# A change to a kernel

A Trainium2 kernel in raw Bass. Each change is traced through the code before it is run; then its result is given, and at the end why.

## The inputs

From the reference program:

~~~python
kernel_name = 'mk_conv_attn_hybrid_d4_conv_nchw512_r4_16571d'
~~~

The reference program's inputs, by name, type and shape:

~~~text
x: float32 [16, 128, 16, 16]
L0_conv_memory: float32 [256, 128]
L1_conv_w1: float32 [384, 128]
L1_conv_b1: float32 [384]
L1_conv_wa: float32 [128, 128]
L1_conv_ba: float32 [128]
L1_conv_wb: float32 [384, 128]
L1_conv_bb: float32 [384]
L1_conv_w2: float32 [128, 128]
L1_conv_b2: float32 [128]
L2_attn_wq: float32 [128, 128]
L2_attn_wk: float32 [128, 128]
L2_attn_wv: float32 [128, 128]
L2_attn_wo: float32 [128, 16]
L2_ffn_gate_w: float32 [16, 128]
L2_ffn_wg: float32 [16, 512, 128]
L2_ffn_wu: float32 [16, 512, 128]
L2_ffn_wd: float32 [16, 128, 512]
L2_ffn_swg: float32 [256, 128]
L2_ffn_swu: float32 [256, 128]
L2_ffn_swd: float32 [128, 256]
L3_attn_w_qkv: float32 [384, 128]
L3_attn_w_out: float32 [128, 128]
L3_ffn_W_router: float32 [128, 8]
L3_ffn_W1: float32 [8, 128, 512]
L3_ffn_b1: float32 [8, 512]
L3_ffn_W2: float32 [8, 512, 128]
L3_ffn_b2: float32 [8, 128]
~~~

## The kernel

This version passes the check below. Parts that the changes do not touch are left out, as marked.

~~~python
from contextlib import ExitStack
import concourse.bass as bass
from concourse import mybir
import numpy as np
F32 = mybir.dt.float32
BF16 = mybir.dt.bfloat16
I32 = mybir.dt.int32
U32 = mybir.dt.uint32
ALU = mybir.AluOpType
ACT = mybir.ActivationFunctionType
AX = mybir.AxisListType
P = 128
C = 128
B, HH, WW = 16, 16, 16
T = HH * WW
NT = B * T // P
MEM = 256
NH, HD = 8, 16
# ... lines 19 to 21 left out
BH = B * NH
# ... lines 23 to 63 left out
def prepare_and_first_norm(nc, top, x, memory, keep):
    with ExitStack() as ctx:
# ... lines 66 to 86 left out
        def _(pool):
            pool.memset(keep.ident[:], 0.0).then_inc(const_ready, 1)
# ... lines 89 to 91 left out
            pool.affine_select(out=keep.ident[:], in_=keep.ident[:], compare_op=ALU.not_equal, fill=1.0,
# ... lines 93 to 127 left out
        def _(pe):
            pe.wait_ge(const_ready, 6)
            pe.wait_ge(mem_step, 2)
            for m in range(2):
                last = pe.transpose(ps_mem[:, m * P:(m + 1) * P], mem_rows[:, m, :], keep.ident[:])
# ... lines 133 to 148 left out
def norm_vector(dve, g, keep, eps=1e-5):
# ... lines 150 to 179 left out
def memory_lookup(nc, top, memory, xs_dram, keep):
    with ExitStack() as ctx:
# ... lines 182 to 189 left out
        row = s.sb("row", [P, 2, 2, C])
# ... lines 191 to 193 left out
        ps_row = [s.ps(f"ps_row{i}", [P, 512]) for i in range(2)]
# ... lines 195 to 231 left out
        def _(pe):
# ... lines 233 to 242 left out
            def turn(b, u, early):
# ... lines 244 to 246 left out
                for h in range(2):
                    last = pe.transpose(ps_row[u][:, h * P:(h + 1) * P], rowm[:, u, h, :], keep.ident[:])
# ... lines 249 to 252 left out
        def _(pool):
            def gather(b, u, early):
# ... lines 255 to 258 left out
                for h in range(2):
                    pool.indirect_dma_start(row[:, u, h, :], None, memory,
# ... lines 261 to 270 left out
        def _(dve):
# ... lines 272 to 297 left out
            def mask(b, u, early):
                dve.wait_ge(hit_ready, b + 1)
                for h in range(2):
# ... lines 301 to 303 left out
                    dve.tensor_scalar(rowm[:, u, h, :], row[:, u, h, :], hit[:, u, h:h + 1], None,
                                      ALU.mult).then_inc(masked, 1)
            def add(b, u, early):
                dve.wait_ge(turned, b + 1)
                dve.tensor_tensor(keep.xc[:, b, :], keep.xc[:, b, :], ps_row[u][:, 0:T], ALU.add).then_inc(added, 1)
# ... lines 309 to 464 left out
def shifted_convolution(nc, top, xs_dram, keep):
    with ExitStack() as ctx:
# ... lines 467 to 506 left out
        def _(act):
            def copy(b, u, early):
# ... lines 509 to 511 left out
                act.activation(both[:, u, 0:4, :], ps_both[u][:, 0, :].rearrange("p (a b) -> p a b", b=C), ACT.Copy).then_inc(copied, 1)
                act.activation(both[:, u, 4, :], ps_both[u][:, 1, 0:C], ACT.Copy).then_inc(copied, 1)
            def store(b, u, early):
                act.wait_ge(turned, b + 1)
                act.activation(keep.t[:, bass.ds(2 * b, 2), :], ps_t[u][:, 0:T].rearrange("p (a b) -> p a b", b=C),
                               ACT.Copy).then_inc(stored, 1)
            lagged(act, B, 2, [(6, store), (2, copy)])
        @block.tensor
        def _(pe):
# ... lines 521 to 536 left out
            def turn(b, u, early):
# ... lines 538 to 540 left out
                for h in range(2):
                    last = pe.transpose(ps_t[u][:, h * P:(h + 1) * P], xnew[:, u, h, :], keep.ident[:])
# ... lines 543 to 545 left out
    def __init__(self, s, keep, name, first=0, end=NT, eps=1e-5):
        self.keep, self.first, self.end, self.eps = keep, first, end, eps
# ... lines 548 to 568 left out
def soft_projections(nc, top, wqkv, wo, q_dram, keep):
    NG = 3 * NH
    with ExitStack() as ctx:
# ... lines 572 to 576 left out
        wod = s.sb("r_wod", [P, NH, HD])
# ... lines 578 to 618 left out
        def _(pool):
# ... lines 620 to 622 left out
            pool.tensor_copy(wod[:], wos[:, None, :].to_broadcast([P, NH, HD])).then_inc(spread, 1)
            pool.wait_ge(spread, 3)
            for n, (v, pat) in enumerate(((wod[:], [0, HD]), (keep.head8[:], None))):
                more = [pat] if pat else []
                pool.affine_select(out=v, in_=v, compare_op=ALU.is_ge, fill=0.0, base=0,
                                   pattern=[[-HD, NH]] + more, channel_multiplier=1).then_inc(spread, 1)
            pool.wait_ge(spread, 5)
            for n, (v, pat) in enumerate(((wod[:], [0, HD]), (keep.head8[:], None))):
                more = [pat] if pat else []
                pool.affine_select(out=v, in_=v, compare_op=ALU.is_ge, fill=0.0, base=HD - 1,
                                   pattern=[[HD, NH]] + more, channel_multiplier=-1).then_inc(spread, 1)
# ... lines 634 to 640 left out
        def _(act):
# ... lines 642 to 651 left out
            def unpack(j, u, early):
                act.wait_ge(soft_turned, j + 1)
                act.activation(q_t[:, bass.ds(j * P, P)], ps_t[u][:, 0:P], ACT.Copy).then_inc(unpacked, 1)
                act.activation(keep.k_t[:, bass.ds(j * P, P)], ps_t[u][:, P:2 * P], ACT.Copy).then_inc(unpacked, 1)
                if not early:
                    act.wait_ge(mixed, j - 1)
                act.activation(vt[:, u, :], ps_t[u][:, 2 * P:3 * P], ACT.Copy).then_inc(unpacked, 1)
            norm_of.root(act)
            act.wait_ge(norm_of.ready, 1)
            lagged(act, NT, 2, [(8, unpack), (5, exp), (0, norm)])
        @block.vector
        def _(dve):
            def x_out(j, u, early):
                dve.wait_ge(turned, j + 1)
                if not early:
                    dve.wait_ge(projected, j - 1)
                dve.tensor_copy(xt[:, u, :], ps_x[u][:, 0:P]).then_inc(xt_ready, 1)
            def find_peak(j, u, early):
                dve.wait_ge(projected, j + 1)
                if not early:
                    dve.wait_ge(centred, j - 1)
                dve.tensor_reduce(peak[:, u, :], ps_q[u][:, 0:3 * C].rearrange("p (g d) -> p g d", d=HD),
                                  AX.X, ALU.max).then_inc(peaked, 1)
            def centre(j, u, early):
                dve.wait_ge(peaked, j + 1)
                if not early:
                    dve.wait_ge(exped, j - 1)
                dve.tensor_tensor(e[:, u], ps_q[u][:, 0:3 * C].rearrange("p (g d) -> p g d", d=HD),
                                  peak[:, u, :, None].to_broadcast([P, NG, HD]), ALU.subtract).then_inc(centred, 1)
            def add_up(j, u, early):
                dve.wait_ge(exped, j + 1)
                if not early:
                    dve.wait_ge(inverted, j - 1)
                dve.tensor_reduce(total[:, u, :], ex[:, u], AX.X, ALU.add).then_inc(summed, 1)
            def invert(j, u, early):
                dve.wait_ge(summed, j + 1)
                if not early:
                    dve.wait_ge(softened, j - 1)
                dve.reciprocal(inv[:, u, :], total[:, u, :]).then_inc(inverted, 1)
            def v_out(j, u, early):
                dve.wait_ge(mixed, j + 1)
                dve.tensor_copy(keep.vp[:, j, :, 0:HD], ps_v[u][:, 0:C].rearrange("p (h d) -> p h d", d=HD)).then_inc(v_ready, 1)
            norm_of.collect(dve)
            norm_of.finish(dve)
            dve.wait_ge(spread, 7)
            lagged(dve, NT, 2, [(6, add_up), (4, find_peak), (6, invert), (4, centre), (10, v_out), (2, x_out)])
        @block.tensor
        def _(pe):
            def turn(j, u, early):
                pe.wait_ge(normed, j + 1)
                if not early:
                    pe.wait_ge(xt_ready, j - 1)
                pe.transpose(ps_x[u][:, 0:P], xn[:, u, :], keep.ident[:]).then_inc(turned, 1)
            def project(j, u, early):
                pe.wait_ge(xt_ready, j + 1)
                if not early:
                    pe.wait_ge(centred, j - 1)
                pe.matmul(ps_q[u][:, 0:3 * C], xt[:, u, :], w[:], start=True, stop=True).then_inc(projected, 1)
            def turn_soft(j, u, early):
                pe.wait_ge(softened, j + 1)
                if not early:
                    pe.wait_ge(unpacked, 3 * (j - 1))
                for n in range(3):
                    last = pe.transpose(ps_t[u][:, n * P:(n + 1) * P], soft[:, u, n * NH:(n + 1) * NH, :], keep.ident[:])
                last.then_inc(soft_turned, 1)
            def mix(j, u, early):
                pe.wait_ge(unpacked, 3 * j + 3)
                if not early:
                    pe.wait_ge(v_ready, j - 1)
                pe.matmul(ps_v[u][:, 0:C], vt[:, u, :], wod[:], start=True, stop=True).then_inc(mixed, 1)
            pe.wait_ge(w_in, 32)
            pe.wait_ge(spread, 7)
            lagged(pe, NT, 2, [(9, mix), (7, turn_soft), (3, project), (1, turn)])
QUARTER = 64
GROUP = 4
NGROUP = T // GROUP
PER_Q = QUARTER // GROUP
ZR = 3
QX = 3
PAIRS = B // 2
PRIORS = 3
SUM_ROWS = 32
HEADS = P // SUM_ROWS
SETS = 2 * NH // HEADS
def rosa_attention(nc, top, q_dram, keep):
# ... lines 737 to 742 stand in the diff
        prior = s.sb("a_prior", [P, PRIORS, T])
        y = s.sb("a_y", [P, 2, T + 1])
        z = s.sb("a_z", [P, ZR, GROUP, T])
        peak = s.sb("a_peak", [P, 2, GROUP])
        bias = s.sb("a_bias", [P, 2, GROUP])
        os = s.sb("a_os", [P, SETS, 2, QUARTER])
        inv = s.sb("a_inv", [P, 2, 2, NH])
        o = s.sb("a_o", [P, 2, NH, HD])
        iota_i = held[3][:, 0:2, :].rearrange("p a b -> p (a b)").bitcast(I32)
        ps_row = [s.ps(f"a_ps_row{i}", [P, 2, 512]) for i in range(2)]
        ps_back = [s.ps(f"a_ps_back{i}", [P, 512]) for i in range(2)]
        ps_score = s.ps("a_ps_score", [P, 512])
        ps_o = s.ps("a_ps_o", [P, 512])
        iota_ready = s.sem("a_iota_ready")
        q_loaded = [s.sem(f"a_q_loaded{i}") for i in range(4)]
        cleared = s.sem("a_cleared")
        qx_dve = s.sem("a_qx_dve")
        qx_pool = s.sem("a_qx_pool")
        scored = s.sem("a_scored")
        score_held = s.sem("a_score_held")
        row_turned = s.sem("a_row_turned")
        prior_ready = s.sem("a_prior_ready")
        scanned = s.sem("a_scanned")
        peaked = s.sem("a_peaked")
        bias_ready = s.sem("a_bias_ready")
        exped = s.sem("a_exped")
        back_turned = s.sem("a_back_turned")
        back_act = s.sem("a_back_act")
        back_dve = s.sem("a_back_dve")
        summed = s.sem("a_summed")
        drained = s.sem("a_drained")
        o_turned = s.sem("a_o_turned")
        inverted = s.sem("a_inverted")
        scaled = s.sem("a_scaled")
        added = s.sem("a_added")
        counted = s.sem("a_counted")
        block = ctx.enter_context(nc.Block())
        place = [[0], [1], [2, 3], [0, 1]]
        chunks = [1, 1, 2, 2]
        units = [(None, 0, b, (0,)) for b in range(B)]
        for i in range(PER_Q):
            units += [(i, 1, b, (0,)) for b in range(B) if 14 * b // B == i]
            units += [(i, 2, b, (0, 1)) for b in range(B // 2) if 1 + 3 * b // 2 == i]
        for i in range(PER_Q):
            units += [(PER_Q + i, 2, b, (0, 1)) for b in range(B // 2, B) if 3 * (b - B // 2) // 2 == i]
            units += [(PER_Q + i, 3, b, (0,)) for b in range(B) if 3 + 11 * b // B == i]
        for i in range(PER_Q):
            units += [(2 * PER_Q + i, 3, b, (1,)) for b in range(B) if 3 + 11 * b // B == i]
        U = len(units)
        assert U == 5 * B
        items = [(n, k) for n in range(U) for k in units[n][3]]
        item_no = {item: no for no, item in enumerate(items)}
        def by_dve(n):
            return units[n][0] is None or units[n][0] < PER_Q
        dve_units = sum(by_dve(n) for n in range(U))
        def wait_spread(eng, n):
            if by_dve(n):
                eng.wait_ge(qx_dve, n + 1)
            else:
                eng.wait_ge(qx_pool, n - dve_units + 1)
        def units_at(g):
            return [n for n in range(U) if units[n][0] == g]
        def items_before(q):
            return sum(units[n][0] is None or units[n][0] < PER_Q * q for n, _ in items)
        def score_buffer(no):
            return ps_score if no >= items_before(2) or no % 2 == 0 else ps_row[0][:, 1]
        def spread(eng, n, done):
            if n >= QX:
                eng.wait_ge(scored, item_no[n - QX, units[n - QX][3][-1]] + 1)
            eng.wait_ge(q_loaded[n % 4], 16 * (n // 4 + 1))
            eng.tensor_tensor(qx[:, n % QX], q_in[:, n % 4, :, None].to_broadcast([P, QUARTER, NH]),
                              keep.head8[:, None, :].to_broadcast([P, QUARTER, NH]), ALU.mult).then_inc(done, 1)
        back_no = {}
        for g in range(NGROUP):
            for k in range(chunks[g // PER_Q]):
                back_no[g, k] = len(back_no)
        def before(no):
            return (no + 1) // 2, no // 2
        def sums_at(g):
            q, i = divmod(g, PER_Q)
            return [(q - 1, i - 2)] if q >= 1 and 2 <= i < 2 + PAIRS else []
        def sum_buffer(q, m):
            return ps_score if q >= 2 and m % 2 else ps_o
        def turn_buffer(q, m):
            return ps_back[m % 2] if q == 3 else sum_buffer(q, m)
        last_sums = [(3, m) for m in range(PAIRS)]
        @block.tensor
        def _(pe):
            def score(n, k):
                _, q, b, _ = units[n]
                no = item_no[n, k]
                wait_spread(pe, n)
                if no >= items_before(2):
                    pe.wait_ge(score_held, no)
                elif no >= 2:
                    pe.wait_ge(score_held, no - 1)
                pe.matmul(score_buffer(no)[:], keep.k_t[:, (2 * b + k) * P:(2 * b + k + 1) * P],
                          qx[:, n % QX], start=True, stop=True).then_inc(scored, 1)
            def turn_rows(g):
                q = g // PER_Q
                pe.wait_ge(score_held, items_before(q))
                if g >= 2:
                    pe.wait_ge(scanned, GROUP * (g - 1))
# ... lines 846 to 853 stand in the diff
                pe.wait_ge(exped, GROUP * (g + 1))
                for k in range(chunks[q]):
                    no = back_no[g, k]
                    if no >= 2:
                        a, d = before(no - 1)
                        if no % 2 == 0:
                            pe.wait_ge(back_act, a)
                        else:
                            pe.wait_ge(back_dve, d)
                    for i in range(GROUP):
                        last = pe.transpose(ps_back[no % 2][:, i * P:(i + 1) * P],
                                            z[:, g % ZR, i, k * P:(k + 1) * P], keep.ident[:])
                    last.then_inc(back_turned, 1)
            def weigh(q, m):
                n = PAIRS * q + m
                if m == 0:
                    a, d = before(back_no[PER_Q * q + PER_Q - 1, chunks[q] - 1] + 1)
                    pe.wait_ge(back_act, a)
                    pe.wait_ge(back_dve, d)
                if q == 3 and m >= 2:
                    pe.wait_ge(drained, n - 1)
                elif n > 2 * PAIRS:
                    pe.wait_ge(scaled, n - 1)
                elif n:
                    pe.wait_ge(scaled, n)
                ps_sum = sum_buffer(q, m)
                for i in range(2):
                    b = 2 * m + i
                    for set_of in range(NH // HEADS):
                        at = (NH // HEADS * i + set_of) * QUARTER
                        for k in range(chunks[q]):
                            for j in range(HEADS):
                                h = HEADS * set_of + j
# ... lines 887 to 893 stand in the diff
                rows = QUARTER * (q % 2 + 1)
                pe.wait_ge(drained, n + 1)
                if q == 3 and m >= 2:
                    pe.wait_ge(scaled, n - 1)
                for i in range(SETS):
                    last = pe.transpose(turn_buffer(q, m)[0:rows, i * P:(i + 1) * P],
                                        os[:, i].rearrange("p a t -> p (a t)")[:, 0:rows], keep.ident[:])
                last.then_inc(o_turned, 1)
            for n in range(B):
                score(n, 0)
            turn_rows(0)
            for g in range(NGROUP):
                beside = [(n, k) for n in units_at(g) for k in units[n][3]]
                if g + 1 < NGROUP:
                    turn_rows(g + 1)
                for q, m in sums_at(g):
                    weigh(q, m)
                for item in beside[:2]:
                    score(*item)
                if g >= 1:
                    turn_back(g - 1)
                for q, m in sums_at(g):
                    turn_sums(q, m)
                for item in beside[2:]:
                    score(*item)
            turn_back(NGROUP - 1)
            for q, m in last_sums:
                weigh(q, m)
                if m:
                    turn_sums(q, m - 1)
            turn_sums(3, PAIRS - 1)
        @block.scalar
        def _(act):
            def hold(n, k):
                _, q, b, _ = units[n]
                no = item_no[n, k]
# ... lines 930 to 946 stand in the diff
                    act.wait_ge(o_turned, PAIRS * q + m)
                act.activation(os[:, :, q % 2, :],
                               sum_buffer(q, m)[:, 0:SETS * QUARTER].rearrange("p (n t) -> p n t", t=QUARTER),
                               ACT.Copy).then_inc(drained, 1)
            def exp(g):
                act.wait_ge(bias_ready, g + 1)
                for i in range(GROUP):
                    n = GROUP * g + i + 1
                    act.activation(z[:, g % ZR, i, 0:n], z[:, g % ZR, i, 0:n], ACT.Exp, bias=bias[:, g % 2, i:i + 1],
                                   scale=10.0).then_inc(exped, 1)
            for n in range(B):
                hold(n, 0)
            act.wait_ge(cleared, 3)
            for g in range(NGROUP):
                if g >= 2:
                    back(g - 2)
                for q, m in sums_at(g):
                    drain(q, m)
                for n in units_at(g):
                    for k in units[n][3]:
                        hold(n, k)
                exp(g)
            back(NGROUP - 2)
            back(NGROUP - 1)
            for q, m in last_sums:
                drain(q, m)
        @block.vector
        def _(dve):
            def scan(r):
                g, i = divmod(r, GROUP)
                nk = chunks[g // PER_Q]
                if i == 0:
                    dve.wait_ge(row_turned, g + 1)
                if r == 0:
                    dve.wait_ge(cleared, 3)
                else:
                    dve.wait_ge(scanned, r)
                if r >= 2:
                    dve.wait_ge(peaked, r - 1)
                at = i * nk * P
                dve.scalar_tensor_tensor(y[:, r % 2, 1:r + 2], y[:, (r + 1) % 2, 0:r + 1], 1.0,
                                         ps_row[g % 2][:, at // 512, at % 512:at % 512 + r + 1],
                                         ALU.add, ALU.mult).then_inc(scanned, 1)
            def add_prior(r):
                g, i = divmod(r, GROUP)
                if i == 0 and g >= ZR:
                    dve.wait_ge(back_turned, back_no[g - ZR, chunks[(g - ZR) // PER_Q] - 1] + 1)
                if i == 0 and g >= 2:
                    dve.wait_ge(exped, GROUP * (g - 1))
                dve.wait_ge(prior_ready, r + 1)
                dve.wait_ge(scanned, r + 1)
                dve.tensor_tensor_reduce(z[:, g % ZR, i, 0:r + 1], y[:, r % 2, 1:r + 2], prior[:, r % PRIORS, 0:r + 1],
                                         1.0, -3.0e38, ALU.add, ALU.max, peak[:, g % 2, i:i + 1]).then_inc(peaked, 1)
            def back(g):
                q = g // PER_Q
                for k in range(chunks[q]):
# ... lines 1003 to 1011 stand in the diff
                sums = turn_buffer(q, m)[rows, :].rearrange("p (i h d) -> p i h d", i=2, d=SUM_ROWS)
                dve.wait_ge(o_turned, n + 1)
                dve.reciprocal(inv[rows, n % 2], sums[:, :, :, HD]).then_inc(inverted, 1)
                dve.wait_ge(inverted, n + 1)
                if n:
                    dve.wait_ge(added, n)
                dve.tensor_tensor(o[rows], sums[:, :, :, 0:HD],
                                  inv[rows, n % 2, :, :, None].to_broadcast([QUARTER, 2, NH, HD]), ALU.mult).then_inc(scaled, 1)
            def count(q, m):
                if q % 2 == 0:
                    return
                dve.wait_ge(added, PAIRS * q + m + 1)
                for b in (2 * m, 2 * m + 1):
                    j = 2 * b + q // 2
                    dve.bn_stats(keep.tbn[:, j, :], keep.t[:, j, :]).then_inc(counted, 1)
            for n in range(B):
                spread(dve, n, qx_dve)
            for n in units_at(0):
                spread(dve, n, qx_dve)
            for g in range(NGROUP):
                for i in range(GROUP):
                    scan(GROUP * g + i)
                    if g or i:
                        add_prior(GROUP * g + i - 1)
                    if i == 0 and g:
                        dve.wait_ge(peaked, GROUP * g)
                        dve.tensor_scalar(bias[:, (g - 1) % 2, :], peak[:, (g - 1) % 2, :], -10.0, None, ALU.mult).then_inc(bias_ready, 1)
                    if i == 2:
                        for q, m in (sums_at(g - 1) if g else []):
                            scale(q, m)
                if g >= 2:
                    back(g - 2)
                for q, m in (sums_at(g - 3) if g >= 3 else []):
                    count(q, m)
                for n in units_at(g + 1):
                    if by_dve(n):
                        spread(dve, n, qx_dve)
            add_prior(T - 1)
            dve.wait_ge(peaked, T)
            dve.tensor_scalar(bias[:, (NGROUP - 1) % 2, :], peak[:, (NGROUP - 1) % 2, :], -10.0, None, ALU.mult).then_inc(bias_ready, 1)
            back(NGROUP - 2)
            back(NGROUP - 1)
            for q, m in last_sums:
                scale(q, m)
                if m:
                    count(q, m - 1)
            count(3, PAIRS - 1)
        @block.sync
        def _(sp):
            for n in range(U):
                _, q, b, _ = units[n]
                if n >= 4:
                    wait_spread(sp, n - 4)
                at = T * b + QUARTER * q
                sp.dma_start(q_in[:, n % 4, :], q_dram[:, at:at + QUARTER]).then_inc(q_loaded[n % 4], 16)
        @block.gpsimd
        def _(pool):
            def position(r):
                if r >= PRIORS:
                    pool.wait_ge(peaked, r - PRIORS + 1)
                pool.tensor_scalar(prior[:, r % PRIORS, 0:r + 1], iota[:, 0:r + 1], 1.0 / (r + 1), None, ALU.mult).then_inc(prior_ready, 1)
            def add(q, m):
                n = PAIRS * q + m
                rows = slice(QUARTER * (q % 2), QUARTER * (q % 2) + QUARTER)
                pool.wait_ge(prior_ready, priors)
                pool.wait_ge(qx_pool, expanded)
                pool.wait_ge(scaled, n + 1)
                j = 4 * m + q // 2
                at = keep.t[rows, j:j + 3:2, :].rearrange("p i (h d) -> p i h d", d=HD)
                pool.tensor_tensor(at, at, o[rows], ALU.add).then_inc(added, 1)
            pool.memset(z[:].rearrange("p a b c -> p (a b c)"), 0.0).then_inc(cleared, 1)
            pool.memset(y[:].rearrange("p a b -> p (a b)"), 0.0).then_inc(cleared, 1)
            pool.iota(iota_i, pattern=[[1, T]], base=0, channel_multiplier=0).then_inc(iota_ready, 1)
            pool.wait_ge(iota_ready, 1)
            pool.tensor_copy(iota[:], iota_i).then_inc(iota_ready, 1)
            pool.wait_ge(iota_ready, 2)
            pool.memset(bias[:].rearrange("p a b -> p (a b)"), 0.0).then_inc(cleared, 1)
            for r in range(GROUP):
                position(r)
            for g in range(NGROUP):
                if g + 1 < NGROUP:
                    for i in range(GROUP):
                        position(GROUP * (g + 1) + i)
# ... lines 1095 to 1097 left out
                priors = min(GROUP * (g + 2), T)
# ... lines 1099 to 1133 left out
def route(nc, top, m, router, loads, xn, keep):
    E, N = m.n, NT * m.n
    name = m.name
    with ExitStack() as ctx:
# ... lines 1138 to 1151 left out
        at = sb("at", [P, NT])
# ... lines 1153 to 1159 left out
        before = sb("before", [P, P])
# ... lines 1161 to 1207 left out
        def _(pe):
            def turn(n):
# ... lines 1210 to 1212 left out
                for i in range(LOT):
                    last = pe.transpose(ps_x[n % 2][:, i * P:(i + 1) * P], xn[0][:, LOT * n + i, 0:C], keep.ident[:])
# ... lines 1215 to 1233 left out
        def _(dve):
# ... lines 1235 to 1256 left out
            then(dve.tensor_reduce(at[:], lg[:], AX.X, ALU.max))
            then(dve.tensor_tensor(lg[:], lg[:], over(at), ALU.subtract))
            dve.wait_ge(exped, 1)
            then(dve.tensor_reduce(at[:], lg[:], AX.X, ALU.add))
            then(dve.reciprocal(inv[:], at[:]))
# ... lines 1262 to 1271 left out
            if not m.swiglu:
                then(dve.tensor_tensor(at[:], m.weight[:, 0, :], m.weight[:, 1, :], ALU.add))
                then(dve.reciprocal(inv[:], at[:]))
# ... lines 1275 to 1307 left out
def dispatch(nc, top, m, xs_dram, xn, shared, keep):
    with ExitStack() as ctx:
# ... lines 1310 to 1346 left out
        def _(act):
            def stage(j, u, early):
                if not early:
                    act.wait_ge(turned, j - 1)
                act.activation(xs[:, u, :], xn[0][:, j, 0:C], ACT.Copy).then_inc(staged, 1)
# ... lines 1352 to 1356 left out
            def h_out(j, u, early):
# ... lines 1358 to 1360 left out
                act.activation(ht[:, u], ps_h[u][:, 0:H].rearrange("p (a b) -> p a b", b=P), ACT.Copy).then_inc(ht_ready, 1)
# ... lines 1362 to 1379 left out
        def _(pe):
            def turn(j, u, early):
# ... lines 1382 to 1384 left out
                pe.transpose(ps_x[u][:, 0:P], xs[:, u, :], keep.ident[:]).then_inc(turned, 1)
# ... lines 1386 to 1390 left out
            def turn_h(j, u, early):
# ... lines 1392 to 1394 left out
                for k in range(HC):
                    last = pe.transpose(ps_h[u][:, k * P:(k + 1) * P], hid[:, u, k * P:(k + 1) * P], keep.ident[:])
# ... lines 1397 to 1408 left out
def experts(nc, top, m, xs_dram, ys_dram, keep):
    name, M = m.name, m.tiles
    with ExitStack() as ctx:
# ... lines 1412 to 1448 left out
        def _(pool):
# ... lines 1450 to 1454 left out
            def place(j, u, early):
# ... lines 1456 to 1462 left out
            else:
                weights_in(pool)
                lagged(pool, M, XR, [(0, place), (6, store)])
# ... lines 1466 to 1468 left out
        def _(pe):
            def turn(j, u, early):
# ... lines 1471 to 1473 left out
                pe.transpose(ps_x[u % 2][:, 0:P], xin[:, u, 0:C], keep.ident[:]).then_inc(turned, 1)
# ... lines 1475 to 1495 left out
        def _(act):
            def place(j, u, early):
# ... lines 1498 to 1500 left out
                act.activation(w_up[0][:, u % 2, :], m.up[0][:, e, :], ACT.Copy).then_inc(placed[0], 1)
                if again(j, 4):
                    act.wait_ge(downed, j - 3)
                act.activation(w_down[:, u % 4], m.down[:, e], ACT.Copy).then_inc(down_placed, 1)
# ... lines 1505 to 1510 left out
            lagged(act, M, XR, ([(3, silu)] if m.swiglu else []) + [(1, place)])
        @block.vector
        def _(dve):
# ... lines 1514 to 1518 left out
            def place(j, u, early):
# ... lines 1520 to 1546 left out
            lagged(dve, M, XR, [(5, y_out), (1, x_out)] + ([(1, place)] if m.swiglu else []) + [(3, hidden)])
# ... lines 1548 to 1551 left out
def combine(nc, top, m, ys_dram, keep, tiles=NT, out=None):
    name = m.name
    with ExitStack() as ctx:
# ... lines 1555 to 1599 left out
        def _(pe):
            for b in range(B):
# ... lines 1602 to 1604 left out
                for h in range(2):
                    last = pe.transpose(ps_t[b % 4][:, h * P:(h + 1) * P], keep.t[:, 2 * b + h, :], keep.ident[:])
                last.then_inc(turned, 1)
        @block.scalar
        def _(act):
            def copy(b, u, early):
# ... lines 1611 to 1613 left out
                act.activation(image[:, u, :], ps_t[u][:, 0:T], ACT.Copy).then_inc(copied, 1)
# ... lines 1615 to 1639 left out
def causal_attention(nc, top, wqk, wv, wout, m, ys_dram, keep):
    with ExitStack() as ctx:
# ... lines 1642 to 1651 left out
        kx = s.sb("c_kx", [P, 2, NH, T])
        vx = s.sb("c_vx", [P, 2, 2, NH, HD + 1])
# ... lines 1654 to 1656 left out
        inv = s.sb("c_inv", [P, 2, 2 * NH])
        on = s.sb("c_on", [P, 2, 2 * NH, HD])
# ... lines 1659 to 1665 left out
        (w_in, const, normed, turned, xt_ready, qk_done, v_done, qk_out, v_out, kx_ready, scored, peaked, centred,
         exped, e_turned, back_act, back_dve, weighed, inverted, o_ready, o_turned, ot_ready, y_done, added) = (
            s.sem("c_" + x) for x in ("w_in", "const", "normed", "turned", "xt_ready", "qk_done", "v_done", "qk_out",
                                      "v_out", "kx_ready", "scored", "peaked", "centred", "exped", "e_turned",
                                      "back_act", "back_dve", "weighed", "inverted", "o_ready", "o_turned",
# ... lines 1671 to 1692 left out
        def _(pool):
            pool.tensor_copy(ident_b[:], keep.ident[:]).then_inc(const, 1)
# ... lines 1695 to 1703 left out
            def spread(b, i, u, early):
# ... lines 1705 to 1707 left out
                pool.tensor_tensor(kx[:, u], k_[:, u, None, :].to_broadcast([P, NH, T]),
                                   keep.head8[:, :, None].to_broadcast([P, NH, T]), ALU.mult).then_inc(kx_ready, 1)
            timetable(pool, [(4, False, spread)])
        @block.scalar
        def _(act):
# ... lines 1713 to 1721 left out
            def qk(b, i, u, early):
# ... lines 1723 to 1726 left out
                act.activation(q[:, u, :], ps_qk[:, 0:T], ACT.Copy).then_inc(qk_out, 1)
                act.activation(k_[:, u, :], ps_qk[:, T:2 * T], ACT.Copy).then_inc(qk_out, 1)
# ... lines 1729 to 1731 left out
            def back(b, i, u, early):
                if i % 2 == 0:
# ... lines 1734 to 1738 left out
                    act.activation(pt[:, 0, :], ps_t[0][:], ACT.Copy).then_inc(back_act, 1)
            def ot_out(b, i, u, early):
# ... lines 1741 to 1743 left out
                act.activation(ot[:, u].rearrange("p a b -> p (a b)"), ps_x[:, 0:T], ACT.Copy).then_inc(ot_ready, 1)
# ... lines 1745 to 1751 left out
        def _(dve):
# ... lines 1753 to 1774 left out
            def back(b, i, u, early):
                if i % 2 == 1:
# ... lines 1777 to 1779 left out
                    dve.tensor_copy(pt[:, 1, :], ps_t[1][:]).then_inc(back_dve, 1)
            def o_norm(b, i, u, early):
                sums = ps_o[:, 0:2 * NH * (HD + 1)].rearrange("p (g d) -> p g d", d=HD + 1)
# ... lines 1783 to 1787 left out
                dve.tensor_tensor(on[:, u], sums[:, :, 0:HD], inv[:, u, :, None].to_broadcast([P, 2 * NH, HD]), ALU.mult).then_inc(o_ready, 1)
# ... lines 1789 to 1819 left out
        def _(pe):
            def turn_x(b, i, u, early):
# ... lines 1822 to 1827 left out
                for h in range(2):
                    last = pe.transpose(ps_x[:, h * P:(h + 1) * P], xn[:, u, h, :], keep.ident[:])
# ... lines 1830 to 1853 left out
            def turn_e(b, i, u, early):
                pe.wait_ge(exped, UN * b + i + 1)
                if not early or UN * b + i >= 2:
                    pe.wait_ge(back_act if i % 2 == 0 else back_dve, 3 * b + i // 2)
                for n in range(4):
                    last = pe.transpose(ps_t[i % 2][:, n * P:(n + 1) * P], e[:, i % 3, n * P:(n + 1) * P], keep.ident[:])
                last.then_inc(e_turned, 1)
            def weigh(b, i, u, early):
                tile, h0, heads, keys = unit(i)
                pe.wait_ge(back_act if i % 2 == 0 else back_dve, 3 * b + i // 2 + 1)
                if i == 0 and (not isinstance(b, int) or b):
                    pe.wait_ge(o_ready, b)
                chunks = keys // P
                for n in range(heads):
                    h = h0 + n
                    at = (tile * NH + h) * (HD + 1)
                    for c in range(chunks):
                        last = pe.matmul(ps_o[:, at:at + HD + 1], pt[:, i % 2, (n * chunks + c) * P:(n * chunks + c + 1) * P],
                                         vx[:, u, c, h, :], start=(c == 0), stop=(c == chunks - 1))
                last.then_inc(weighed, 1)
            def turn_o(b, i, u, early):
# ... lines 1875 to 1878 left out
                for h in range(2):
                    last = pe.transpose(ps_x[:, h * P:(h + 1) * P], on[:, u, h * NH:(h + 1) * NH, :], keep.ident[:])
# ... lines 1881 to 1895 left out
def hybrid(nc, a, out):
# ... lines 1897 to 1899 left out
    with ExitStack() as ctx:
        keep = Keep()
        keep.spent = []
        s = Space(nc, ctx, keep.spent)
        keep.ident = s.sb("ident", [P, P])
        keep.ones = s.sb("ones", [P, P])
        keep.waited = s.sem("waited")
        keep.t = s.sb("tokens", [P, NT, C])
        keep.tbn = s.sb("tbn", [P, NT, 6])
        keep.tscale = s.sb("tscale", [P, NT])
        keep.tshift = s.sb("tshift", [P, NT])
        keep.head8 = s.sb("head8", [P, NH])
# ... lines 1912 to 1929 left out
        with ExitStack() as attention:
            s = Space(nc, attention, keep.spent)
            keep.k_t = s.sb("k_t", [P, B * T])
            keep.vp_flat = s.sb("vp", [P, NT * NH * (HD + 1) + SUM_ROWS])
            keep.vp = keep.vp_flat[:, 0:NT * NH * (HD + 1)].rearrange("p (j h d) -> p j h d", h=NH, d=HD + 1)
# ... lines 1935 to 1991 left out
~~~

## The check

Each version is built for the chip and then run in the instruction-level simulator with its race detector on. The run must end, and the outputs must be finite and agree with the reference within bounds. A version can fail by a data race, a semaphore race, a deadlock, NaN or inf, wrong values, a read of memory that it has not written, or a refusal by the build. The simulator fills memory that was never written with NaN and refuses most reads of bytes that still belong to an earlier tile.

## Change 1, to the kernel above

~~~diff
--- before.py
+++ after.py
@@ -737,6 +737,7 @@
     with ExitStack() as ctx:
         s = Space(nc, ctx, keep.spent)
         held = [s.sb(f"a_held{i}", [P, QUARTER, BH]) for i in range(4)]
+        lines = [h[:].rearrange("p a b -> p (a b)").rearrange("p (g b r) -> p g b r", b=BH, r=GROUP) for h in held]
         qx = s.sb("a_qx", [P, QX, QUARTER, NH])
         q_in = s.sb("a_q_in", [P, 4, QUARTER])
         iota = s.sb("a_iota", [P, T])
@@ -846,8 +847,8 @@
                 for i in range(GROUP):
                     for k in range(chunks[q]):
                         at = (i * chunks[q] + k) * P
-                        last = pe.transpose(ps_row[g % 2][:, at // 512, at % 512:at % 512 + P],
-                                            held[place[q][k]][:, GROUP * g % QUARTER + i, :], keep.ident[:])
+                        row = lines[place[q][k]][:, g % PER_Q, :, i] if q == 3 else held[place[q][k]][:, GROUP * g % QUARTER + i, :]
+                        last = pe.transpose(ps_row[g % 2][:, at // 512, at % 512:at % 512 + P], row, keep.ident[:])
                 last.then_inc(row_turned, 1)
             def turn_back(g):
                 q = g // PER_Q
@@ -887,7 +888,7 @@
                                 head = ((2 * b + k) * NH + h) * (HD + 1)
                                 last = pe.matmul(ps_sum[SUM_ROWS * j:SUM_ROWS * (j + 1), at:at + QUARTER],
                                                  keep.vp_flat[:, head:head + SUM_ROWS],
-                                                 held[place[q][k]][:, :, NH * b + h], start=(k == 0), stop=(k == chunks[q] - 1))
+                                                 lines[place[q][k]][:, :, NH * b + h, :], start=(k == 0), stop=(k == chunks[q] - 1))
                 last.then_inc(summed, 1)
             def turn_sums(q, m):
                 n = PAIRS * q + m
@@ -930,17 +931,21 @@
                 act.wait_ge(scored, no + 1)
                 if q == 3:
                     act.wait_ge(summed, PAIRS * k + b // 2 + 1)
-                act.activation(held[place[q][k]][:, :, NH * b:NH * b + NH],
-                               score_buffer(no)[:].rearrange("p (t h) -> p t h", h=NH), ACT.Copy).then_inc(score_held, 1)
+                if q == 3:
+                    act.activation(lines[place[q][k]][:, :, NH * b:NH * b + NH, :],
+                                   score_buffer(no)[:].rearrange("p (g r h) -> p g h r", h=NH, r=GROUP),
+                                   ACT.Copy).then_inc(score_held, 1)
+                else:
+                    act.activation(held[place[q][k]][:, :, NH * b:NH * b + NH],
+                                   score_buffer(no)[:].rearrange("p (t h) -> p t h", h=NH), ACT.Copy).then_inc(score_held, 1)
             def back(g):
                 q = g // PER_Q
                 for k in range(chunks[q]):
                     no = back_no[g, k]
                     if no % 2 == 0:
                         act.wait_ge(back_turned, no + 1)
-                        r = GROUP * g % QUARTER
-                        act.activation(held[place[q][k]][:, r:r + GROUP, :].rearrange("p a b -> p (a b)"),
-                                       ps_back[0][:], ACT.Copy).then_inc(back_act, 1)
+                        act.activation(lines[place[q][k]][:, g % PER_Q], ps_back[0][:].rearrange("p (r b) -> p b r", r=GROUP),
+                                       ACT.Copy).then_inc(back_act, 1)
             def drain(q, m):
                 act.wait_ge(summed, PAIRS * q + m + 1)
                 if PAIRS * q + m:
@@ -1003,9 +1008,8 @@
                     no = back_no[g, k]
                     if no % 2 == 1:
                         dve.wait_ge(back_turned, no + 1)
-                        r = GROUP * g % QUARTER
-                        dve.tensor_copy(held[place[q][k]][:, r:r + GROUP, :].rearrange("p a b -> p (a b)"),
-                                        ps_back[1][:]).then_inc(back_dve, 1)
+                        dve.tensor_copy(lines[place[q][k]][:, g % PER_Q],
+                                        ps_back[1][:].rearrange("p (r b) -> p b r", r=GROUP)).then_inc(back_dve, 1)
             def scale(q, m):
                 n = PAIRS * q + m
                 rows = slice(QUARTER * (q % 2), QUARTER * (q % 2) + QUARTER)
~~~

### Trace

1. The diff, hunk by hunk.
 - Hunk 1 adds `lines`, four views of `held[i]` shaped [P, 16, 128, 4]. No new allocation.
 - Hunk 2, `turn_rows`: for q == 3 the transposed row comes from `lines[...][:, g % PER_Q, :, i]`; otherwise it comes from `held` as before.
 - Hunk 3, `weigh`: the moving operand becomes `lines[...][:, :, NH * b + h, :]`.
 - Hunk 4, `hold`: for q == 3 it writes `lines` from a permuted view of the score bank. ACT `back` now writes `lines[...][:, g % PER_Q]` from permuted `ps_back[0]`.
 - Hunk 5, DVE `back`: the same for `ps_back[1]`.
 - No semaphore, wait or increment changes.

2. Addresses of the two layouts. `held[x]` has 64*128 = 8192 floats per partition. In the old layout, row t and column bh lie at t*128 + bh. With t = 4g + i that is 512g + 128i + bh. In `lines`, (g, b, r) lies at 512g + 4b + r. Both place group g inside floats 512g to 512g+511, so the layouts differ only within a group's block. The two-step rearrange has 16*128*4 = 8192, so the sizes agree. Flattening `p a b -> p (a b)` is legal because the tensor is contiguous; `iota_i` does the same.

3. Is every reader matched to the layout of its last writer? For q = 0, 1 and 2, `hold` writes the held layout and `turn_rows` reads `held`. `back` then rewrites the block in lines layout, and `weigh` reads `lines`. For q = 3, `hold` writes lines, `turn_rows` reads lines, `back` writes lines and `weigh` reads lines. The four cases are consistent.

4. Does `back` put the right value in each place? `turn_back` writes `ps_back[no % 2][:, i * P:(i + 1) * P]`, the transpose of `z[:, g % ZR, i, k * P:(k + 1) * P]`. Bank column i*128 + bh therefore holds row i of the group. `rearrange("p (r b) -> p b r", r=GROUP)` gives [P, 128, 4] with steps 1 and 128, so element (b, r) is column 128r + b. It lands at 512(g%16) + 4b + r. The output shape [P, 128, 4] agrees. For g = 0, g = 20 (block 4) and g = 63 (block 15) the block index equals the old `GROUP * g % QUARTER` divided by 4: 0, 4 and 15.

5. Does `back` in the new layout destroy rows not yet transposed? It touches all 512 floats of its block, as the old write did. `turn_rows(g)` reads only block g%16 of each chunk. Its increment `row_turned` reaches `scan`, then `peaked`, `bias_ready`, `exped`, `turn_back`, `back_turned` and `back`. The whole block has been read before `back(g)` can start. `turn_rows(g + 1)` runs ahead in another block. This closes.

6. The case q = 3 on reused buffers. `place[3] = [0, 1]`, so `hold` overwrites `held[0]` while other pairs of quarter 0 are still waiting to be weighed there. Could a column write in one layout hit bytes of an unread pair in the other? `hold` writes `lines[...][:, :, NH * b:NH * b + NH, :]`, floats 512g + 32b to 512g + 32b + 31. `weigh(0, m)` reads 512g + 4(8b+h) + r for b = 2m and 2m+1, precisely the same bytes for the same b.
 - First trip: b = 0 is held at g = 19, with `act.wait_ge(summed, PAIRS * k + b // 2 + 1)` = 1. `weigh(0, 0)` is issued at g = 18, and its last matmul increments `summed`.
 - Middle: b = 8 has i = 3 + 88//16 = 8, g = 24, and waits for 5, which is `weigh(0, 4)` at g = 22.
 - Last: b = 15 is at g = 29 and waits for 8, which is `weigh(0, 7)` at g = 25.
 - For k = 1 the wait is 8 + b//2 + 1, after `weigh(1, b//2)`.
 The Trainium skill's TensorE page has matmuls complete in program order, so the increment on the last matmul covers both batches of the pair. An old-layout write here would have spread over other batches, and the q == 3 branch avoids that.

7. Could a q = 3 write meet the backs or row reads of quarter 0 or 1? `weigh(q, 0)` waits for `back_act` and `back_dve` of the quarter's last group and chunk, and those follow all its row transposes. `hold` waits on `summed`, so it comes after all of them. It closes.

8. Does the q = 3 hold put scores correctly? `score` writes [P, 512] from `qx[:, n % QX]`, [64, 8], so column 8t + h. `"p (g r h) -> p g h r"` with h = 8, r = 4 gives g = 16 and element (g, h, r) at 32g + 8r + h = 8(4g + r) + h. The output shape [P, 16, 8, 4] matches. `score_buffer(no)` may be `ps_row[0][:, 1]`, also 512 wide. Partition plus three free dims fits the four-pair operand pattern; the read and write are fp32.

9. `turn_rows` for q = 3: `lines[...][:, g % 16, :, i]` is [P, 128] with step 4, bh in order, for row 4(g%16) + i. At g = 48, i = 0 it reads 4b; at g = 63, i = 3 it reads 7680 + 4b + 3, at most 8191, in bounds. `score_held` is waited for at `items_before(3)`, so all 16 batches of both chunks are present. The partition dim is untouched and the free step is an ordinary element step, so the operand is legal for TensorE.

10. `weigh`: the moving view is [P, 16, 4], steps 512 and 1, read as t = 4g + r, 64 columns in time order against an output of [32, 64]. Can a 3-D moving operand meet a 2-D output? `score` already gives `qx[:, n % QX]` of [P, 64, 8] to a [P, 512] output. The maximum address is 15*512 + 127*4 + 3 = 8191. It closes.

11. Other users of the buffers: `iota_i` takes `held[3][:, 0:2, :]`, and ACT waits for `cleared` at 3 before any hold into `held[3]`; that is unchanged. Bank use, semaphore counts and engines are unaltered, so no new collision or cycle arises.

12. Weighing up: the change is a permutation inside each 512-float block, with every reader matched to the layout of its last writer. The riskiest access is the q = 3 hold over quarter 0's weights, closed by `act.wait_ge(summed, PAIRS * k + b // 2 + 1)` together with the equal byte ranges per batch. A small doubt remains over the builder's treatment of the four-dim activation. The forecast is a pass.

Verdict before the run: it passes the check (chance of passing: 92 in 100).

### Result

The version passed the check. It also gave the right result on a Trainium2 chip.

## Why change 1 passed

A near version failed with a data race:

~~~text
RaceCondition: Single-core race (core 0)
READ(a_held0) without proper synchronization with prior op WRITE(a_held0) which is Activation instruction #412, but this READ is only synchronized with Activation instructions through #411.
Prior Instruction I-5340 : ACT Activation wait:S[a_summed]>=1 out=[dt.float32@a_held0_set:[[8192, 128], [128, 64], [1, 8]]] in=[dt.float32@a_ps_score_set:[[512, 128], [1, 512]], 0, 1, 0] func=ActivationFunctionType.Copy  update:S[a_score_held]++1
[cut]
~~~

From that version to this one:

~~~diff
--- before.py
+++ after.py
@@ -848,6 +848,6 @@
                     for k in range(chunks[q]):
                         at = (i * chunks[q] + k) * P
-                        last = pe.transpose(ps_row[g % 2][:, at // 512, at % 512:at % 512 + P],
-                                            held[place[q][k]][:, GROUP * g % QUARTER + i, :], keep.ident[:])
+                        row = lines[place[q][k]][:, g % PER_Q, :, i] if q == 3 else held[place[q][k]][:, GROUP * g % QUARTER + i, :]
+                        last = pe.transpose(ps_row[g % 2][:, at // 512, at % 512:at % 512 + P], row, keep.ident[:])
                 last.then_inc(row_turned, 1)
             def turn_back(g):
@@ -932,6 +932,11 @@
                 if q == 3:
                     act.wait_ge(summed, PAIRS * k + b // 2 + 1)
-                act.activation(held[place[q][k]][:, :, NH * b:NH * b + NH],
-                               score_buffer(no)[:].rearrange("p (t h) -> p t h", h=NH), ACT.Copy).then_inc(score_held, 1)
+                if q == 3:
+                    act.activation(lines[place[q][k]][:, :, NH * b:NH * b + NH, :],
+                                   score_buffer(no)[:].rearrange("p (g r h) -> p g h r", h=NH, r=GROUP),
+                                   ACT.Copy).then_inc(score_held, 1)
+                else:
+                    act.activation(held[place[q][k]][:, :, NH * b:NH * b + NH],
+                                   score_buffer(no)[:].rearrange("p (t h) -> p t h", h=NH), ACT.Copy).then_inc(score_held, 1)
             def back(g):
                 q = g // PER_Q
~~~

The riskiest place is quarter 3's `hold`, which overwrites `held[0]` while later pairs of quarter 0 still await `weigh`. Its guard, `act.wait_ge(summed, PAIRS * k + b // 2 + 1)`, covers the pair that contains `b` and the pairs weighed before it, but no later pair. That suffices only if the write touches no later pair's bytes.

In the passing version, `lines[place[q][k]][:, :, NH * b:NH * b + NH, :]` writes floats 512g+32b to 512g+32b+31, exactly what `weigh` reads for `b`.

The near version kept the `held` write for quarter 3. The message prints it as `[128, 64], [1, 8]` on `a_held0` after `a_summed>=1`, so b is 0 or 1; no offset is printed, and b=0 is likely. Row 4g+i then covers floats 512g+128i to +7, which in `lines` are heads 32i and 32i+1: batches 0, 4, 8 and 12. Batches 4, 8 and 12 belong to pairs 2, 4 and 6, which a count of 1 does not cover.

The reader is cut from the message; it is likely `weigh(0, 2)` at g=20. The last score before it waits for the hold just ahead of b=0's, which fits "through #411".

The rule comes from the code, confirmed by the message: a wait per pair protects a write only while the write touches no later pair's bytes.

The trace in hindsight. The forecast was right. Step 6 decided it: it compared the bytes of the quarter 3 write with those `weigh` reads per batch, checked the waits at b=0, 8 and 15, and stated that an old-layout write "would have spread over other batches", which is what the near version's race shows. The recount agrees: g=19, 24 and 29 for the holds, g=18, 22 and 25 for the weighs, and 8191 as the highest float. Step 12's doubt about the "four-dim activation" is settled by the build, the simulator and the chip run. No step rested on left-out lines.

To carry over. When a buffer's layout changes while another stage refills it piece by piece behind per-pair waits, compute the bytes of each refill write in the new layout and check that they belong only to the pairs its wait covers.
